# A change to a kernel

A Trainium2 kernel in raw Bass. Each change is traced through the code before it is run; then its result is given, and at the end why.

## The inputs

From the reference program:

~~~python
kernel_name = 'mk_conv_attn_hybrid_d4_conv_nchw128_r4_ca248a'
~~~

The reference program's inputs, by name, type and shape:

~~~text
x: float32 [16, 32, 16, 16]
L0_conv_A: float32 [16, 16]
L0_conv_Bm: float32 [16, 64]
L0_conv_Cm: float32 [64, 16]
L0_conv_D: float32 [64]
L0_conv_W_in: float32 [64, 32]
L0_conv_b_in: float32 [64]
L0_conv_W_out: float32 [32, 64]
L0_conv_b_out: float32 [32]
L0_conv_gamma: float32 [32]
L0_conv_beta: float32 [32]
L1_conv_w1: float32 [16, 32]
L1_conv_b1: float32 [16]
L1_conv_a1: float32 []
L1_conv_w2: float32 [16, 32]
L1_conv_b2: float32 [16]
L1_conv_a2: float32 []
L1_conv_wa: float32 [32, 32]
L1_conv_ba: float32 [32]
L1_conv_aa: float32 []
L2_attn_wq: float32 [32, 32]
L2_attn_wk: float32 [32, 32]
L2_attn_wv: float32 [32, 32]
L2_attn_wo: float32 [32, 32]
L2_attn_lora_A_q: float32 [8, 32]
L2_attn_lora_B_q: float32 [32, 8]
L2_attn_lora_A_k: float32 [8, 32]
L2_attn_lora_B_k: float32 [32, 8]
L2_attn_lora_A_v: float32 [8, 32]
L2_attn_lora_B_v: float32 [32, 8]
L2_ffn_W: float32 [32, 32]
L2_ffn_V: float32 [32, 32]
L2_ffn_gamma: float32 [32]
L2_ffn_beta: float32 [32]
L3_attn_fwd_in_proj: float32 [32, 164]
L3_attn_fwd_conv_w: float32 [96, 4]
L3_attn_fwd_conv_b: float32 [96]
L3_attn_fwd_A_log: float32 [4]
L3_attn_fwd_dt_bias: float32 [4]
L3_attn_fwd_D: float32 [4]
L3_attn_fwd_norm_w: float32 [64]
L3_attn_fwd_out_proj: float32 [64, 32]
L3_attn_bwd_in_proj: float32 [32, 164]
L3_attn_bwd_conv_w: float32 [96, 4]
L3_attn_bwd_conv_b: float32 [96]
L3_attn_bwd_A_log: float32 [4]
L3_attn_bwd_dt_bias: float32 [4]
L3_attn_bwd_D: float32 [4]
L3_attn_bwd_norm_w: float32 [64]
L3_attn_bwd_out_proj: float32 [64, 32]
L3_ffn_ffn_w1: float32 [33, 19, 32, 128]
L3_ffn_ffn_b1: float32 [33, 19, 128]
L3_ffn_ffn_w2: float32 [33, 19, 128, 32]
L3_ffn_ffn_b2: float32 [33, 19, 32]
L3_ffn_wq: float32 [33, 19, 32, 32]
L3_ffn_wk: float32 [33, 19, 32, 32]
L3_ffn_wv: float32 [33, 19, 32, 32]
L3_ffn_wo: float32 [33, 19, 32, 32]
L3_ffn_attn_mask: bool [33, 19]
L3_ffn_ffn_mask: bool [33, 19]
~~~

## The kernel

This version passes the check below. Parts that the changes do not touch are left out, as marked.

~~~python
from contextlib import ExitStack
import numpy as np
import concourse.bass as bass
from concourse import mybir
ALU = mybir.AluOpType
ACT = mybir.ActivationFunctionType
F32 = mybir.dt.float32
BF16 = mybir.dt.bfloat16
U32 = mybir.dt.uint32
I32 = mybir.dt.int32
AX = mybir.AxisListType.X
P = 128
B, C, T = 16, 32, 256
G = P // C
J = B // G
N = J * T
HALF = N // 2
# ... lines 18 to 24 left out
NB, NOPS, HID = 33, 19, 128
ARENA = 31232
STATES = B * (T + 1)
# ... lines 28 to 32 left out
assert np.prod(STEPS) >= NB
# ... lines 34 to 66 left out
def hybrid_block(nc, x, weights, consts, w1, w2_biases, wq, wk, wv, wo, attn_mask, ffn_mask, out):
    with ExitStack() as ctx:
        def sb(name, shape, dt=F32):
            return ctx.enter_context(nc.sbuf_tensor(name, shape, dt))
        class Signals(dict):
            def __missing__(self, what):
                self[what] = ctx.enter_context(nc.semaphore("s_" + what.replace(" ", "_")))
                return self[what]
        s = Signals()
        class Chain:
            def __init__(self, eng, sem):
                self.eng, self.sem, self.n = eng, sem, 0
            def __call__(self, ins):
                self.n += 1
                ins.then_inc(self.sem, 1)
                self.eng.wait_ge(self.sem, self.n)
        ps = ctx.enter_context(nc.psum_tensor("ps", [P, 8, HALF], F32))
        wsb = sb("wsb", [P, NW])
        csb = sb("csb", [P, NC], BF16)
# ... lines 86 to 91 left out
        def CB_pair(first, second):
            assert CCOL[first][0] + CCOL[first][1] == CCOL[second][0]
            return csb[:, CCOL[first][0]:CCOL[second][0] + CCOL[second][1]]
        def banks(a, b):
            return ps[:, a:b, :].rearrange("p a b -> p (a b)")
        X = sb("X", [P, N])
        xc = sb("xc", [P, N])
        sq = sb("sq", [P, N])
        sigma = sb("sigma", [P, J * TT * G])
        xn = sb("xn", [P, N])
        u_w = sb("u_w", [P, P])
        g1 = sb("g1", [P, P])
        g2 = sb("g2", [P, P])
        d_wout = sb("d_wout", [E2, P])
        z_b = sb("z_b", [E2, 1])
        u_b = sb("u_b", [P, 1])
        o_b = sb("o_b", [P, 1])
        bn6 = sb("bn6", [P, J, 6])
        mv = sb("mv", [P, J, 2])
        rstd = sb("rstd", [P, J])
        prob = sb("prob", [P, 2, 3 * HALF])
        prob6 = prob[:].rearrange("p a (b c) -> p (a b) c", c=HALF)
        oat = sb("oat", [P, N])
        lora = sb("lora", [P, 3, P])
        den = sb("den", [P, N])
        vt = sb("vt", [P, J * TT, P])
        arena = sb("arena", [P, ARENA])
        states = arena[:, ARENA - STATES:].rearrange("p (g j t) -> p g j t", g=G, j=J)
        class Arena:
            def __init__(self):
                self.at = 0
            def __call__(self, *dims):
                n = int(np.prod(dims))
                v = arena[:, self.at:self.at + n]
                self.at += n
                assert self.at <= ARENA - STATES
# ... lines 128 to 131 left out
        at = Arena()
        pr = at(3, N)
        pm = at(3, N)
# ... lines 135 to 137 left out
        at = Arena()
        wqkv = sb("wqkv", [P, 3, P])
        wrot = sb("wrot", [P, 2, P])
        qk = at(2, N)
        qrs = at(N)
# ... lines 143 to 145 left out
        nm = sb("nm", [P, 2, P], BF16)
        fst = sb("fst", [P, 8])
        at = Arena()
# ... lines 149 to 154 left out
        bp = at(N)
        cp = at(N)
# ... lines 157 to 166 left out
        c3 = sb("c3", [P, J, T + 1], BF16)
        by_token = sb("by_token", [P, HEADS * N], BF16)
        low = lambda t: t.bitcast(BF16).rearrange("p (a n) -> p a n", n=N)
        key_side = ((low(xc[:]), low(sq[:])), (low(den[:]), low(vt[:].rearrange("p a b -> p (a b)"))))
        prob_flat = prob[:].rearrange("p a b -> p (a b)")
        query_side = (by_token[:].rearrange("p (h n) -> p h n", h=HEADS), low(prob_flat[:, 0:2 * N]))
        projected = prob_flat[:, 2 * N:3 * N]
        xr = x.rearrange("(j g) c h w -> (g c) j (h w)", g=G)
        Xj = X[:].rearrange("p (j t) -> p j t", j=J)
        def halves(t):
            return [t[:, h * HALF:(h + 1) * HALF] for h in range(2)]
        def norm_tensor(pe, n):
            for h in range(2):
                pe.wait_ge(s["X ready"], n + 1)
                nc.tensor.matmul(ps[:, h, :], W("centre"), halves(X)[h], start=True, stop=True).then_inc(s["centred"], 1)
            for h in range(2):
                pe.wait_ge(s["squares"], 2 * n + h + 1)
                nc.tensor.matmul(ps[:, 6 + h, :], W("block"), halves(sq)[h], start=True, stop=True).then_inc(s["variance"], 1)
        def norm_vector(dve, n):
            for h in range(2):
                dve.wait_ge(s["1/sigma"], 2 * n + h + 1)
                nc.vector.tensor_tensor(halves(xn)[h], halves(sq)[h], ps[:, h, :], ALU.mult).then_inc(s["normalised"], 1)
        def norm_scalar(act, n):
            if n in (0, 3):
                act.preload_act_table_set(EXP_LN)
            for h in range(2):
                act.wait_ge(s["centred"], 2 * n + h + 1)
                nc.scalar.activation(halves(sq)[h], ps[:, h, :], ACT.Square, scale=C ** -0.5).then_inc(s["squares"], 1)
            for h in range(2):
                act.wait_ge(s["variance"], 2 * n + h + 1)
                nc.scalar.activation(halves(sq)[h], ps[:, 6 + h, :], ACT.Ln, bias=W("eps")).then_inc(s["log variance"], 1)
                act.wait_ge(s["log variance"], 2 * n + h + 1)
                nc.scalar.activation(halves(sq)[h], halves(sq)[h], ACT.Exp, scale=-0.5).then_inc(s["1/sigma"], 1)
        xnj = xn[:].rearrange("p (j t) -> p j t", j=J)
# ... lines 201 to 243 left out
        def add_bank_out(dve, n, k):
            dve.wait_ge(s["bank out"], BANKS * n + k + 1)
            cols = Xj[:, :, STEP_BANK * k:STEP_BANK * (k + 1)]
            return nc.vector.tensor_tensor(cols, cols, ps[:, k, 0:P].rearrange("p (j t) -> p j t", j=J), ALU.add)
        def gate(dve, link, d, j):
            dve.wait_ge(s["M products"], 3 * B * d + 12 * (j + 1))
            link(nc.vector.scalar_tensor_tensor(yg[:, j, :], xf[:, j, :], W(("fwd", "bwd")[d] + "_D"), ps[:, 6 + j % 2, :],
                                                ALU.mult, ALU.add))
            dve.wait_ge(s["M z"], 4 * (d + 1))
            nc.vector.tensor_tensor(yg[:, j, :], yg[:, j, :], zf[:, j, :], ALU.mult).then_inc(s["M y"], 1)
        def decay_part(link, d, part):
            rows, dst = cs[ROWS * d:ROWS * (d + 1), :, :], c3[ROWS * part:ROWS * (part + 1), :, :]
            link(nc.vector.tensor_copy(dst, rows))
            if part < 2:
                link(nc.vector.tensor_tensor(rows, rows, dst, ALU.subtract))
        def decay_operand(d, k):
            sums = c3[:, :, 1 - d:1 - d + T]
            if k < G:
                return nc.vector.tensor_scalar(key_side[d][k // 2][:, k % 2, :].rearrange("p (j t) -> p j t", j=J), sums,
                                               W("key_rows")[:, k:k + 1], W("query_ones")[:, k:k + 1], ALU.mult, ALU.add)
            h = k - G
            return nc.vector.tensor_scalar(query_side[d][:, h, :].rearrange("p (j t) -> p j t", j=J), sums,
                                           W("query_rows")[:, h:h + 1], W("key_minus_ones")[:, h:h + 1], ALU.mult, ALU.add)
        at = Arena()
        arriving = at(HID + C + 2)
# ... lines 269 to 274 stand in the diff
        rq = at(2, N)
        rkz = at(G, J, T)
        rmb = at(J * TT * G)
        h0 = sb("h0", [C, C])
        best = sb("best", [1, 8])
        op_at = sb("op_at", [1, 8], U32)
        masks = at(2 * NB * NOPS)[0:1, :].bitcast(I32).rearrange("p (m e) -> p m e", m=2)
        scratch = prob[0:1].rearrange("p a b -> p (a b)")
        following = scratch[:, 0:(NB + 1) * NOPS * 3].rearrange("p (n o w) -> p n o w", n=NB + 1, w=3)
# ... lines 284 to 292 stand in the diff
            after = [eng.alloc_register(r) for r in ("next_block", "next_attention_mask", "next_ffn_mask")] if pick is not None else []
            for r in after:
                eng.reg_mov(r, 0)
            eng.wait_ge(s["op picked"], 1)
            eng.reg_load(op, op_at[0:1, 0:1])
            eng.reg_load([at, use_a, use_f], acting[0:1, bass.ds(nc.s_assert_within(eng.snap(op), 0, NOPS - 1) * 3, 3)])
            def look(to):
# ... lines 300 to 331 stand in the diff
        def _(sp):
            sp.dma_start(Xj, xr).then_inc(s["x loaded"], 16)
            l0 = COL["L1_w1T"][0]
            sp.dma_start(wsb[:, 0:l0], weights[:, 0:l0]).then_inc(s["L0 weights loaded"], 16)
            sp.dma_start(wsb[:, l0:], weights[:, l0:]).then_inc(s["weights loaded"], 16)
            sp.dma_start(csb[:], consts).then_inc(s["consts loaded"], 16)
            sp.dma_start(masks[:, 0, :], attn_mask.rearrange("(a n) o -> a (n o)", a=1)).then_inc(s["masks loaded"], 16)
            sp.dma_start(masks[:, 1, :], ffn_mask.rearrange("(a n) o -> a (n o)", a=1)).then_inc(s["masks loaded"], 16)
            sp.wait_ge(s["M weights"], 1)
            sp.wait_ge(s["normalised"], 8)
            for i in range(K):
# ... lines 343 to 365 stand in the diff
            pe.wait_ge(s["L0 weights loaded"], 16)
            nc.tensor.matmul(ps[:, 4, 0:P], W("L0_W_in", E2), W("L0_BmT", E2), start=True, stop=True)
            nc.tensor.matmul(ps[:, 4, P:2 * P], W("L0_Cm", E2), W("L0_W_outT", E2), start=True, stop=True)
            nc.tensor.matmul(ps[0:E2, 5, 0:1], W("L0_W_inT", C), W("L0_beta", C), start=True, stop=True).then_inc(s["L0 folds"], 1)
            pe.wait_ge(s["L0 z bias"], 1)
# ... lines 371 to 374 left out
            pe.wait_ge(s["L0 weights"], 1)
# ... lines 376 to 378 left out
            for h in range(2):
                nc.tensor.matmul(ps[:, 6 + h, :], g2[:], halves(xn)[h], start=True, stop=True).then_inc(s["L0 skip"], 1)
            recur_tensor(pe, 0, NS, u_w[:], W("L0_AT", NS)[:, 0:NS], g1[0:NS, 0:C])
            pe.wait_ge(s["weights loaded"], 16)
# ... lines 383 to 386 left out
            for i, w in enumerate(("L1_w2T", "L1_w1T", "L1_waT")):
                for h in range(2):
                    nc.tensor.matmul(ps[:, 2 * i + h, :], W(w), halves(xn)[h], start=True, stop=True).then_inc(s["L1 proj"], 1)
# ... lines 390 to 430 left out
            pe.wait_ge(s["L2 weights"], 1)
            pe.wait_ge(s["normalised"], 4)
            for i, w in enumerate((wqkv[:, 1, :], wrot[:, 1, :], wqkv[:, 0, :], wrot[:, 0, :])):
                for h in range(2):
                    mm = nc.tensor.matmul(ps[:, 2 * i + h, :], w, halves(xn)[h], start=True, stop=True)
                mm.then_inc(s["L2 proj"], 1)
            pe.wait_ge(s["L2 rotated"], 1)
            for jt in range(J * TT):
                mm = nc.tensor.matmul(ps[:, jt // 4, (jt % 4) * P:(jt % 4 + 1) * P], xn[:, jt * P:(jt + 1) * P], wqkv[:, 2, :],
# ... lines 440 to 445 left out
            for u in range(UNITS + 5):
                if u < UNITS:
# ... lines 448 to 454 left out
                    if part == 0:
                        nc.tensor.matmul(bank, CB("identb"), CB("mask_above").unsqueeze(1).to_broadcast([P, HEADS, P]),
# ... lines 457 to 460 left out
                    else:
# ... lines 462 to 464 left out
                        mm = nc.tensor.matmul(bank.rearrange("p (h k) -> p h k", h=2)[:, :, P:T], CB("identb"),
                                              CB("mask_above").unsqueeze(1).to_broadcast([P, 2, P]), start=False, stop=True)
# ... lines 467 to 496 left out
            for h in range(2):
                nc.tensor.matmul(ps[:, 4 + h, :], W("F_WT"), halves(xn)[h], start=True, stop=True).then_inc(s["F proj"], 1)
# ... lines 499 to 506 left out
            for h in range(2):
                mm = nc.tensor.matmul(ps[0:2 * ROWS, 4 + h, :], W("M_dtW"), halves(xn)[h], start=True, stop=True)
# ... lines 509 to 517 left out
            def project_z(d):
                for gp in range(2):
                    for h in range(2):
                        nc.tensor.matmul(ps[:, 2 * gp + h, :], W(("fwd", "bwd")[d] + "_z")[:, gp * P:(gp + 1) * P], halves(xn)[h],
# ... lines 522 to 541 left out
            pe.wait_ge(s["M weights"], 1)
# ... lines 543 to 550 left out
            for d in range(2):
# ... lines 552 to 583 left out
                for n in range(3 * B + 4):
                    if n < 3 * B:
# ... lines 586 to 588 left out
                        count = 3 * B * d + n
                        if count >= 4:
                            pe.wait_ge(s["M decay"], count - 3)
                        diag = st_ == tt_
                        if diag:
                            nc.tensor.matmul(ps[:, n % 4, :], CB("identb"),
                                             CB("mask_below" if d == 0 else "mask_above").unsqueeze(1).to_broadcast([P, HEADS, P]),
# ... lines 596 to 612 left out
                    if n >= 5 and n % 2 == 1:
# ... lines 614 to 617 left out
                        first = part == (0 if tt_ == 0 else 1 + d)
# ... lines 619 to 623 left out
                        for i in range(2):
                            for one in range(2):
                                g = (b + one) % G
                                for pair in range(2):
                                    h = 2 * pair + i
                                    rows = slice(E2 * one + C * pair, E2 * one + C * (pair + 1))
                                    mm = nc.tensor.matmul(ps[rows, 6 + j % 2, c0:c0 + P], xdt[:, j * TT + st_, g, h, :],
                                                          gram[:, (m + one) % 6, h * P:(h + 1) * P],
                                                          start=(first and i == 0), stop=(last and i == 1))
# ... lines 633 to 635 left out
                        project_last(0)
            pe.wait_ge(s["M gram"], 6 * B)
            for j in range(1, J):
                project_last(j)
            for h in range(2):
                pe.wait_ge(s["X halves"], h + 1)
# ... lines 642 to 648 stand in the diff
                    for h in range(2):
                        mm = nc.tensor.matmul(ps[:, 2 * m + h, :], wbd[:, m, :], halves(xn)[h], start=True, stop=True)
                    mm.then_inc(s["R proj"], 1)
                pe.wait_ge(s["R copied"], n * 3 + 3)
                for jt in range(J * TT):
                    mm = nc.tensor.matmul(ps[:, 6 + jt // 4, (jt % 4) * P:(jt % 4 + 1) * P], oat[:, jt * P:(jt + 1) * P],
# ... lines 655 to 671 left out
                for b in range(B + 1):
                    if b < B:
# ... lines 674 to 676 left out
                        for kt in range(TT):
                            nc.tensor.matmul(ps[:, b % 4, kt * T:(kt + 1) * T], rkz[:, g, j, kt * P:(kt + 1) * P], q[:, j, :],
                                             start=(kt == 0), stop=False)
                            for qt in range(TT):
                                row = (j * TT + qt) * G + g
                                for part in range(2):
                                    c0 = kt * T + qt * P
                                    mm = nc.tensor.matmul(ps[:, b % 4, c0:c0 + P],
                                                          CB("identb", rows)[:, row:row + 1].to_broadcast([rows, P]),
# ... lines 686 to 694 left out
                                             start=(kt == 0), stop=(kt == TT - 1))
                            mm = nc.tensor.matmul(ps[C * g:C * g + C, 6 + j // 2, cols], W("ones32"), pk,
                                                  start=(kt == 0), stop=(kt == TT - 1))
                        mm.then_inc(s["R pv"], 1)
                pe.wait_ge(s["R attended"], n + 1)
                for h in range(2):
# ... lines 701 to 707 stand in the diff
                nc.tensor.matmul(ps[0:1, 7, P:P + C], token_hidden, w2s, start=True, stop=False)
                nc.tensor.matmul(ps[0:1, 7, P:P + C], b2s, W("ident")[:, 0:C], start=False, stop=True).then_inc(s["R first out"], 1)
                pe.wait_ge(s["normalised"], 10)
                for k in range(2 * G):
                    h, rows = k // G, slice(C * (k % G), C * (k % G) + C)
                    if k == 2 * G - 1:
                        pe.wait_ge(s["op picked"], step + 1)
                    nc.tensor.matmul(ps[:, k, :], w1s[rows, :], halves(xn)[h][rows, :], start=True, stop=True)\
                        .then_inc(s["R hidden"], 1)
                for h in range(2):
                    for name in ("R relu scalar", "R relu vector"):
                        pe.wait_ge(s[name], n * 4 + (2 * h + 2))
                    for g in range(G):
                        nc.tensor.matmul(ps[C * g:C * g + C, h, :], w2s, hidden[:, G * h + g, :], start=True, stop=True)\
                            .then_inc(s["R ffn out"], 1)
            routed("tensor", pe, attention, feed_forward)
        @block.scalar
        def _(act):
# ... lines 726 to 795 left out
            act.wait_ge(s["M dt steps"], 1)
# ... lines 797 to 807 left out
            def sigmas(d):
                for h in range(2):
                    act.wait_ge(s["M mean squares"], 2 * d + h + 1)
                    nc.scalar.activation(halves(oat)[h], halves(oat)[h] if d == 0 else ps[:, 4 + h, :], ACT.Ln, bias=W("eps"))\
                        .then_inc(s["M log"], 1)
                    act.wait_ge(s["M log"], 2 * d + h + 1)
                    nc.scalar.activation(halves(oat)[h], halves(oat)[h], ACT.Exp, scale=-0.5).then_inc(s["M sigma"], 1)
# ... lines 815 to 824 left out
            for d in range(2):
# ... lines 826 to 837 left out
                if d == 1:
                    for h in range(2):
                        act.wait_ge(s["M mean squares"], h + 1)
                        nc.scalar.activation(halves(oat)[h], ps[:, 4 + h, :], ACT.Copy).then_inc(s["M mean squares saved"], 1)
# ... lines 842 to 848 left out
                for n in range(3 * B):
                    count = 3 * B * d + n
                    act.wait_ge(s["M exponent"], count + 1)
                    if count >= 3:
                        act.wait_ge(s["M gram"], count - 2)
# ... lines 854 to 866 left out
                sigma_last(j)
            for h in range(2):
                act.wait_ge(s["centred"], 8 + h + 1)
                nc.scalar.activation(halves(sq)[h], ps[:, h, :], ACT.Square, scale=C ** -0.5).then_inc(s["squares"], 1)
                act.wait_ge(s["variance"], 8 + h + 1)
# ... lines 872 to 878 stand in the diff
                act.wait_ge(s["R values turned"], n + 1)
                nc.scalar.activation(vt[:].rearrange("p a b -> p (a b)"), banks(6, 8), ACT.Copy).then_inc(s["R values by token"], 1)
                for b in range(B):
                    act.wait_ge(s["R scores T"], n * B + (b + 1))
# ... lines 883 to 889 stand in the diff
                    act.wait_ge(s["R hidden"], n * 8 + (k + 1))
                    nc.scalar.activation(hidden[:, k, :], ps[:, k, :], ACT.Relu, bias=b1s).then_inc(s["R relu scalar"], 1)
            routed("scalar", act, attention, feed_forward)
        @block.vector
        def _(dve):
            link = Chain(dve, s["vector step"])
            dve.wait_ge(s["x loaded"], 16)
            nc.vector.memset(states[:, :, :, 0:1], 0.0).then_inc(s["X ready"], 1)
            dve.wait_ge(s["L0 weights loaded"], 16)
            nc.vector.tensor_scalar(d_wout[:], W("L0_W_outT", E2), W("L0_D", E2), None, ALU.mult).then_inc(s["L0 d_wout"], 1)
            dve.wait_ge(s["L0 folds"], 1)
            nc.vector.tensor_tensor(z_b[:], W("L0_b_in", E2), ps[0:E2, 5, 0:1], ALU.add).then_inc(s["L0 d_wout"], 1)
# ... lines 902 to 907 left out
            nc.vector.tensor_tensor(o_b[:], W("L0_b_out"), ps[:, 5, 1:2], ALU.add).then_inc(s["L0 weights"], 1)
            norm_vector(dve, 0)
            def bias_bank(k):
                dve.wait_ge(s["bank filled"], fills(0, k, G))
                nc.vector.tensor_scalar(ps[0:NS, k, :], ps[0:NS, k, :], u_b[0:NS], None, ALU.add).then_inc(s["bank biased"], 1)
            bias_bank(0)
            for h in range(2):
                dve.wait_ge(s["L0 skip"], h + 1)
                nc.vector.scalar_tensor_tensor(halves(X)[h], ps[:, 6 + h, :], o_b[:], halves(X)[h], ALU.add, ALU.add)\
                    .then_inc(s["L0 skip added"], 1)
            dve.wait_ge(s["L0 skip added"], 2)
            bias_bank(1)
            dve.wait_ge(s["masks loaded"], 32)
# ... lines 921 to 935 stand in the diff
                    add_bank_out(dve, 0, k - 1)
                if 0 < k < BANKS - 1:
                    bias_bank(k + 1)
            link(add_bank_out(dve, 0, BANKS - 1))
            for j in range(J):
                ins = nc.vector.bn_stats(bn6[:, j, :], Xj[:, j, :])
            link(ins)
# ... lines 943 to 946 left out
            link(nc.vector.tensor_copy(lora[:].rearrange("p a b -> p (a b)"), ps[:, 0, 0:3 * P]))
            dve.wait_ge(s["gn sigma"], 1)
            for j in range(J):
                ins = nc.vector.tensor_scalar(xn[:, j * T:(j + 1) * T], Xj[:, j, :], mv[:, j, 0:1], rstd[:, j:j + 1],
                                              ALU.subtract, ALU.mult)
            ins.then_inc(s["gn done"], 1)
            for i, w in enumerate("qkv"):
                link(nc.vector.scalar_tensor_tensor(wqkv[:, i, :], lora[:, i, :], 2.0,
                                                    W("block"), ALU.mult, ALU.mult))
                link(nc.vector.tensor_tensor(wqkv[:, i, :], wqkv[:, i, :], W(f"L2_w{w}T"), ALU.add))
# ... lines 957 to 961 left out
            ins.then_inc(s["L2 weights"], 1)
            def prelu(i, slope):
                dve.wait_ge(s["L1 biased"], i + 1)
                link(nc.vector.tensor_scalar(pm[:, i, :], pr[:, i, :], 0.0, W(slope), ALU.min, ALU.mult))
                nc.vector.scalar_tensor_tensor(pm[:, i, :], pr[:, i, :], 0.0, pm[:, i, :], ALU.max, ALU.add)\
# ... lines 967 to 974 left out
            for b in range(B + 1):
                if b < B:
# ... lines 977 to 979 left out
                    link(nc.vector.reduce_max(softmax1[:, b % 3, 0, :], ps[:, b % 3, :].rearrange("p (q k) -> p q k", q=TT), AX))
                    nc.vector.tensor_scalar(softmax1[:, b % 3, 1, :], softmax1[:, b % 3, 0, :], -1.0, None, ALU.mult)\
                        .then_inc(s["L1 minus max"], 1)
                if b >= 1:
                    v = b - 1
                    dve.wait_ge(s["L1 exp"], v + 1)
                    link(nc.vector.reciprocal(softmax1[:, v % 3, 3, :], softmax1[:, v % 3, 2, :]))
                    rows = by_query1[:, v % 3, :].rearrange("p (q k) -> p q k", q=TT)
                    nc.vector.tensor_tensor(rows, rows, softmax1[:, v % 3, 3, :].unsqueeze(2).to_broadcast([P, TT, T]), ALU.mult)\
                        .then_inc(s["L1 probabilities"], 1)
            for h in range(2):
                dve.wait_ge(s["L1 pv"], J // 2 * (h + 1))
                ins = nc.vector.tensor_tensor(halves(X)[h], halves(X)[h], ps[:, 6 + h, :], ALU.add)
            ins.then_inc(s["X ready"], 1)
            norm_vector(dve, 1)
            for i in range(2):
                dve.wait_ge(s["L2 proj"], 2 * i + 2)
                angle = [W(t).unsqueeze(1).to_broadcast([P, J, T]) for t in ("cos", "sin")]
# ... lines 998 to 1000 left out
                link(nc.vector.tensor_tensor(qrs.rearrange("p (j t) -> p j t", j=J), angle[1], bank[1], ALU.mult))
                ins = nc.vector.tensor_tensor(dst, dst, qrs, ALU.add)
# ... lines 1003 to 1010 left out
            for u in range(UNITS + 6):
# ... lines 1012 to 1015 left out
                if u < UNITS:
# ... lines 1017 to 1020 left out
                    link(nc.vector.reduce_max(softmax[:, u % 3, 0, 0:heads], ps[:, u % 3, :].rearrange("p (h k) -> p h k", h=heads), AX))
                    nc.vector.tensor_scalar(softmax[:, u % 3, 1, 0:heads], softmax[:, u % 3, 0, 0:heads], -HD ** -0.5, None, ALU.mult)\
                        .then_inc(s["L2 minus max"], 1)
                if u >= 1 and u - 1 < UNITS:
# ... lines 1025 to 1027 left out
                    link(nc.vector.reciprocal(softmax[:, v % 3, 3, 0:heads], softmax[:, v % 3, 2, 0:heads]))
                    rows = by_query[:, v % 3, :].rearrange("p (h k) -> p h k", h=heads)
                    nc.vector.tensor_tensor(rows, rows, softmax[:, v % 3, 3, 0:heads].unsqueeze(2)
                                            .to_broadcast([P, heads, HALF // heads]), ALU.mult).then_inc(s["L2 probabilities"], 1)
# ... lines 1032 to 1037 left out
                if u >= 8 and (u - 8) % 3 == 0:
                    b = (u - 8) // 3
                    dve.wait_ge(s["L2 out"], b + 1)
                    rows = X[C * (b % G):C * (b % G) + C, (b // G) * T:(b // G + 1) * T]
                    ins = nc.vector.tensor_tensor(rows, rows, ps[C * (b % G):C * (b % G) + C, 6 + b % 2, T:2 * T], ALU.add)
                    ins.then_inc(s["L2 added"] if b < B - 1 else s["X ready"], 1)
# ... lines 1044 to 1047 left out
            link(ins)
            link(nc.vector.bn_aggr(fst[:, 0:2], bn6[:, 0:2, :].rearrange("p a b -> p (a b)")))
            nc.vector.scalar_tensor_tensor(fst[:, 1:2], fst[:, 0:1], fst[:, 0:1], fst[:, 1:2], ALU.mult, ALU.add)\
                .then_inc(s["F row stats"], 1)
            dve.wait_ge(s["F stats"], 1)
            link(nc.vector.tensor_copy(fst[:, 2:4], ps[:, 6, 0:2]))
            link(nc.vector.tensor_tensor(fst[:, 4:5], fst[:, 2:3], fst[:, 2:3], ALU.mult))
            nc.vector.tensor_tensor(fst[:, 3:4], fst[:, 3:4], fst[:, 4:5], ALU.subtract).then_inc(s["F variance"], 1)
            dve.wait_ge(s["F sigma"], 1)
            link(nc.vector.tensor_tensor(fst[:, 5:6], fst[:, 3:4], W("F_gamma"), ALU.mult))
            link(nc.vector.tensor_tensor(fst[:, 6:7], fst[:, 2:3], fst[:, 5:6], ALU.mult))
            link(nc.vector.tensor_tensor(fst[:, 6:7], W("F_beta"), fst[:, 6:7], ALU.subtract))
            for tc in range(TT):
                cols = slice(tc * P, (tc + 1) * P)
                nc.vector.tensor_scalar(xn[:].rearrange("p (j t) -> p j t", j=J)[:, :, cols],
                                        banks(4, 6).rearrange("p (j t) -> p j t", j=J)[:, :, cols], fst[:, 5:6], fst[:, 6:7],
                                        ALU.mult, ALU.add).then_inc(s["F input"], 1)
            nc.vector.memset(wbc.rearrange("p a b c -> p (a b c)"), 0.0)
            nc.vector.memset(xs[:, :, :, 0:K - 1], 0.0)
            link(nc.vector.memset(xs[:, :, :, T:T + K - 1], 0.0))
# ... lines 1068 to 1074 left out
            ins.then_inc(s["M weights"], 1)
            for k in range(BANKS):
                ins = add_bank_out(dve, 1, k)
            ins.then_inc(s["X ready"], 1)
# ... lines 1079 to 1081 left out
            link(nc.vector.tensor_scalar(drow[0:rows, 0, :], ps[0:rows, 4:6, :].rearrange("p a b -> p (a b)"),
                                         W("M_dt_bias", rows), None, ALU.add))
            nc.vector.scalar_tensor_tensor(drow[0:rows, 1, :], drow[0:rows, 0, :], -1.0, drow[0:rows, 0, :], ALU.mult, ALU.min)\
                .then_inc(s["M dt steps"], 1)
            dve.wait_ge(s["M dt log"], 1)
            nc.vector.scalar_tensor_tensor(drow[0:rows, 3, :], drow[0:rows, 0, :], 0.0, drow[0:rows, 1, :], ALU.max, ALU.add)\
# ... lines 1088 to 1092 left out
            link(nc.vector.tensor_scalar(drow[0:rows, 2, :], drow[0:rows, 3, :], fst[0:rows, 4:5], W("M_sign", rows),
                                         ALU.mult, ALU.mult))
            for j in range(J):
                ins = nc.vector.tensor_tensor_scan(cs[0:rows, j, 1:T + 1], drow[0:rows, 1, 0:T], drow[0:rows, 2, j * T:(j + 1) * T],
                                                   0.0, ALU.mult, ALU.add)
            link(ins)
            for part in range(3):
                decay_part(link, 0, part)
# ... lines 1101 to 1103 left out
            def add_last(j):
# ... lines 1105 to 1107 left out
                link(nc.vector.tensor_tensor(oat[:, cols], oat[:, cols], ps[:, LAST_OUT[j], 0:T], ALU.mult))
                ins = nc.vector.tensor_tensor(X[:, cols], X[:, cols], oat[:, cols], ALU.add)
                if j % 2 == 1:
                    ins.then_inc(s["X halves"], 1)
            for d, name in enumerate(("fwd", "bwd")):
# ... lines 1113 to 1116 left out
                def times_dt(q):
                    dve.wait_ge(s["M x turned"], 4 * d + q + 1)
                    for i in range(2):
                        ins = nc.vector.tensor_tensor(
# ... lines 1121 to 1124 left out
                            [:, :, d * ROWS // 2:d * ROWS // 2 + 2 * G, i:i + 1].to_broadcast([P, 2, 2 * G, PH]), ALU.mult)
# ... lines 1126 to 1135 left out
                for n in range(3 * B):
                    count = 3 * B * d + n
                    dve.wait_ge(s["M CB"], 3 * B // 4 * d + n // 4 + 1)
                    dve.wait_ge(s["M decay"], count + 1)
                    if count >= 6:
                        dve.wait_ge(s["M products"], count - 5)
                    nc.vector.tensor_tensor(gram[:, n % 6, :].rearrange("p (h t) -> p h t", h=HEADS),
                                            decay[:, n % 3, :].rearrange("p (h t) -> p h t", h=HEADS),
                                            ps[:, 4 + n // 4 % 2, (n % 4) * P:(n % 4 + 1) * P].unsqueeze(1).to_broadcast([P, HEADS, P]),
# ... lines 1145 to 1149 left out
                    if n % 12 == 6 and n > 12:
                        gate(dve, link, d, n // 12 - 1)
                    if d == 0 and n in (6, 9, 12):
                        decay_part(link, 1, n // 3 - 2)
# ... lines 1154 to 1157 left out
                    if d == 1 and n % 12 == 8:
                        dve.wait_ge(s["M sigma"], 2)
                        cols = slice((n // 12) * T, (n // 12 + 1) * T)
                        link(nc.vector.tensor_tensor(projected[:, cols], projected[:, cols], oat[:, cols], ALU.mult))
                        ins = nc.vector.tensor_tensor(X[:, cols], X[:, cols], projected[:, cols], ALU.add)
# ... lines 1163 to 1166 left out
                gate(dve, link, d, J - 1)
            for j in range(1, J):
                add_last(j)
            def normalise(h):
                dve.wait_ge(s["1/sigma"], 8 + h + 1)
                nc.vector.tensor_tensor(halves(xn)[h], halves(sq)[h], ps[:, h, :], ALU.mult).then_inc(s["normalised"], 1)
            picks = s["first of tokens"]
            def pick(n):
                nc.vector.transpose(h0[:], xn[0:C, 0:C]).then_inc(picks, 1)
                dve.wait_ge(picks, n * 3 + 1)
                dve.sem_inc(s["vector pick step"], 1)
                nc.vector.max(best[:], h0[0:1, 0:NOPS]).then_inc(picks, 1)
                dve.wait_ge(picks, n * 3 + 2)
                dve.sem_inc(s["vector pick step"], 1)
# ... lines 1181 to 1187 stand in the diff
                                                  w4[:, m, :].unsqueeze(1).to_broadcast([P, G, C]),
                                                  W("block").rearrange("p (g c) -> p g c", g=G), ALU.mult)
                ins.then_inc(s["R attention weights spread"], 1)
                dve.wait_ge(s["R copied"], n * 3 + 2)
                for g in range(G):
                    ins = nc.vector.tensor_scalar(rkz[:, g, :, :].rearrange("p j t -> p (j t)"), rq[:, 1, :],
                                                  W("group_mask")[:, g:g + 1], None, ALU.mult)
                ins.then_inc(s["R keys"], 1)
                for b in range(B):
                    j, g = b // G, b % G
                    dve.wait_ge(s["R scores"], n * B + (b + 1))
                    nc.vector.reduce_max(rmb.rearrange("p (j q g) -> p j q g", j=J, q=TT)[:, j, :, g],
                                         ps[:, b % 4, :].rearrange("p (q k) -> p q k", q=TT), AX).then_inc(s["R max"], 1)
                dve.wait_ge(s["R max rows"], n + 1)
                rows = J * TT * G
                nc.vector.tensor_copy(rnm[:, 0, :], ps[0:rows, 4, 0:P]).then_inc(s["R max parts"], 1)
                dve.wait_ge(s["R max parts"], n * 2 + 1)
                nc.vector.tensor_tensor(rnm[:, 1, :], ps[0:rows, 4, 0:P], rnm[:, 0, :], ALU.subtract).then_inc(s["R max parts"], 1)
                for h in range(2):
                    dve.wait_ge(s["R pv"], n * B + B // 2 * (h + 1))
                    cols = slice(h * HALF, (h + 1) * HALF)
                    nc.vector.reciprocal(den[:, cols], banks(6, 8)[:, cols]).then_inc(s["R reciprocal"], 1)
                    dve.wait_ge(s["R reciprocal"], n * 2 + (h + 1))
                    ins = nc.vector.tensor_tensor(oat[:, cols], den[:, cols], banks(4, 6)[:, cols], ALU.mult)
                ins.then_inc(s["R attended"], 1)
# ... lines 1213 to 1226 stand in the diff
                    nc.vector.tensor_scalar(hidden[:, k, :], ps[:, k, :], b1s, 0.0, ALU.add, ALU.max)\
                        .then_inc(s["R relu vector"], 1)
                def out_half(h):
                    dve.wait_ge(s["R ffn out"], n * 8 + 4 * (h + 1))
                    nc.vector.tensor_scalar(halves(xn)[h], ps[:, h, :], b2s, None, ALU.add).then_inc(s["R ffn written"], 1)
                relu(1)
                relu(3)
                relu(5)
                relu(7)
                look()
                out_half(0)
                out_half(1)
                dve.wait_ge(s["R ffn written"], n * 2 + 2)
            dve.sem_inc(s["R weights taken"], 1)
            normalise(0)
            dve.wait_ge(s["normalised"], 9)
# ... lines 1243 to 1251 stand in the diff
        out[C * g:C * g + w.shape[0], C * g:C * g + w.shape[1]] = w
    return out
def _slots(v):
    out = np.zeros(v.shape[:-1] + (G, C), np.float32)
    out[..., :, :v.shape[-1]] = v[..., None, :]
    return out.reshape(v.shape[:-1] + (P,))
def _pack(a):
    w = np.zeros((P, NW), np.float32)
    def put(name, v):
        at, width = COL[name]
# ... lines 1262 to 1293 left out
    for n in ("w1", "w2", "wa"):
# ... lines 1295 to 1348 left out
        at, width = CCOL[name]
# ... lines 1350 to 1359 left out
def kernel(**inputs):
# ... lines 1361 to 1364 left out
    arrays = {
        "x": np.ascontiguousarray(a["x"]),
        "weights": _pack(a),
        "consts": _pack_consts(mybir.dt.np(BF16)),
        "w1": a["L3_ffn_ffn_w1"],
        "w2_biases": np.concatenate([a["L3_ffn_ffn_w2"], a["L3_ffn_ffn_b1"][..., None], np.tile(a["L3_ffn_ffn_b2"], G)[..., None]], -1),
# ... lines 1371 to 1378 left out
~~~

## The check

Each version is built for the chip and then run in the instruction-level simulator with its race detector on. The run must end, and the outputs must be finite and agree with the reference within bounds. A version can fail by a data race, a semaphore race, a deadlock, NaN or inf, wrong values, a read of memory that it has not written, or a refusal by the build. The simulator fills memory that was never written with NaN and refuses most reads of bytes that still belong to an earlier tile. The race detector takes semaphore waits and drains, with what follows from them, as order. Queue order serves between TensorE's matmuls and transposes, except in the row-tile case below; on another engine it does not order a compute instruction's write after an earlier compute instruction's read, whatever the distance. It also counts as data races, when nothing orders them, two engines on one PSUM bank and 32-partition quadrant, reads included; two matmuls from different row tiles of one tiling mode into one bank and quadrant; and two Pool instructions in which different Q7 cores both read or both write the same 16 partitions, the cores being counted from each operand's start partition. A wait on an engine's compute instruction covers its earlier compute instructions. Most reads of SBUF or PSUM bytes last written under another tensor's name are refused, padding included.

## Change 1, to the kernel above

~~~diff
--- before.py
+++ after.py
@@ -269,6 +269,7 @@
         expert = at(HID + C + 2)
         w1s, w2s, b1s, b2s = expert[:, 0:HID], expert[:, HID:HID + C], expert[:, HID + C:HID + C + 1], expert[:, HID + C + 1:]
         token_hidden = at(1)
+        total = at(N)
         w4 = at(4, C)
         wbd = at(4, P)
         hidden = at(2 * G, HALF)
@@ -284,9 +285,12 @@
         idle = scratch[:, (NB + 1) * NOPS * 3:(NB + 1) * NOPS * 3 + NB * NOPS].rearrange("p (n o) -> p n o", n=NB)
         carried = sb("carried", [1, NOPS, 3])
         acting = sb("acting", [1, (NB + 1) * NOPS * 3], I32)
+        candidates = sb("candidates", [1, NOPS], I32)
+        first_experts = arena[:, ARENA - STATES:ARENA - STATES + NOPS * (HID + C + 2)].rearrange("p (o w) -> p o w", o=NOPS)
+        by_flat = lambda w: w.rearrange("n o c d -> (n o) c d")
         rnm = nm[0:J * TT * G]
-        def routed(name, eng, attention, feed_forward, pick=None):
-            count = [eng.alloc_register(f"n_{what}") for what in ("pick", "attention", "ffn")]
+        def routed(name, eng, attention, feed_forward, pick=None, add_up=None):
+            count = [eng.alloc_register(f"n_{what}") for what in ("pick", "attention", "ffn", "fetched")]
             for r in count:
                 eng.reg_mov(r, 0)
             op, at, use_a, use_f = (eng.alloc_register(r) for r in ("op", "block", "attention_mask", "ffn_mask"))
@@ -300,32 +304,42 @@
                 eng.wait_ge(s["op picked"], eng.snap(count[0]) + 1)
                 eng.sem_inc(s[name + " saw the pick"], 1)
                 eng.reg_load(op, op_at[0:1, 0:1])
-                entry = nc.s_assert_within(eng.snap(at) * NOPS + NOPS + eng.snap(op), 0, (NB + 1) * NOPS - 1)
+                entry = nc.s_assert_within(eng.snap(at) + eng.snap(op), 0, (NB + 1) * NOPS - 1)
                 eng.reg_load(to, acting[0:1, bass.ds(entry * 3, 3)])
-            def step():
-                i = nc.s_assert_within(eng.snap(at), 0, NB - 1)
-                o = nc.s_assert_within(eng.snap(op), 0, NOPS - 1)
+            def step(initial=False):
+                flat = nc.s_assert_within(eng.snap(at) + eng.snap(op) - NOPS, 0, NB * NOPS - 1)
                 with eng.If_ne(use_a, 0):
-                    attention(i, o, eng.snap(count[1]))
+                    attention(flat, eng.snap(count[1]))
                     eng.reg_add(count[1], count[1], 1)
                 eng.reg_add(count[0], count[0], 1)
                 with eng.If_ne(use_f, 0):
+                    if initial:
+                        source = nc.s_assert_within(eng.snap(op), 0, NOPS - 1)
+                    else:
+                        source = None
                     if pick is not None:
-                        feed_forward(i, o, eng.snap(count[2]), eng.snap(count[0]), lambda: look(after))
+                        feed_forward(flat, eng.snap(count[2]), eng.snap(count[0]), eng.snap(count[3]), source, lambda: look(after))
                     else:
-                        feed_forward(i, o, eng.snap(count[2]), eng.snap(count[0]))
+                        feed_forward(flat, eng.snap(count[2]), eng.snap(count[0]), eng.snap(count[3]), source)
                     eng.reg_add(count[2], count[2], 1)
+                    if not initial:
+                        eng.reg_add(count[3], count[3], 1)
                 if pick is not None:
                     with eng.If_eq(use_f, 0):
                         pick(eng.snap(count[0]))
                         look(after)
                     for to, r in zip((at, use_a, use_f), after):
                         eng.reg_mov(to, r)
+                    add_up()
                 else:
                     look([at, use_a, use_f])
+            limit = (NB + 1) * NOPS
+            with eng.If_lt(at, limit):
+                step(initial=True)
             outer, middle, inner = STEPS
-            with eng.Fori(0, outer), eng.If_lt(at, NB), eng.Fori(0, middle), eng.If_lt(at, NB), eng.Fori(0, inner), eng.If_lt(at, NB):
+            with eng.Fori(0, outer), eng.If_lt(at, limit), eng.Fori(0, middle), eng.If_lt(at, limit), eng.Fori(0, inner), eng.If_lt(at, limit):
                 step()
+            return count[0]
         M_BLOCKS = (((0, 0), (0, 1), (1, 1)), ((0, 0), (1, 0), (1, 1)))
         block = ctx.enter_context(nc.Block())
         @block.sync
@@ -343,23 +357,34 @@
                 for g in range(G):
                     sp.dma_start(xs[C * i:C * i + C, :, g, K - 1 - i:K - 1 - i + T],
                                  xn[C * g:C * g + C, :].rearrange("p (j t) -> p j t", j=J)).then_inc(s["M stack"], 16)
+            sp.wait_ge(s["candidates ready"], 1)
+            at = sp.alloc_register("candidate")
+            for o in range(NOPS):
+                sp.reg_load(at, candidates[0:1, o:o + 1])
+                flat = nc.s_assert_within(sp.snap(at) + (o - NOPS), 0, NB * NOPS - 1)
+                sp.dma_start(first_experts[:, o, 0:HID], by_flat(w1)[bass.ds(flat, 1), :, :]
+                             .to_broadcast([G, C, HID])).then_inc(s["first experts"], 16)
+                sp.dma_start(first_experts[:, o, HID:], by_flat(w2_biases)[bass.ds(flat, 1), :, :]
+                             .rearrange("a c d -> (a c) d")).then_inc(s["first experts"], 16)
             sp.wait_ge(s["normalised"], 9)
-            def attention(i, op, n):
+            def attention(flat, n):
                 for m, w in enumerate((wq, wk, wv, wo)):
-                    sp.dma_start(w4[:, m, :], w[bass.ds(i, 1), bass.ds(op, 1), :, :].rearrange("a b c d -> (a b) c d")
+                    sp.dma_start(w4[:, m, :], by_flat(w)[bass.ds(flat, 1), :, :]
                                  .to_broadcast([G, C, C])).then_inc(s["R attention weights"], 16)
-            def feed_forward(i, op, n, step):
-                at = (bass.ds(i, 1), bass.ds(op, 1))
-                sp.wait_ge(s["R weights taken"], n + 1)
-                sp.dma_start(arriving[:, 0:HID], w1[at[0], at[1], :, :].rearrange("a b c d -> (a b) c d").to_broadcast([G, C, HID]))\
-                    .then_inc(s["R weights"], 16)
-                sp.dma_start(arriving[:, HID:], w2_biases[at[0], at[1], :, :].rearrange("a b c d -> (a b c) d"))\
-                    .then_inc(s["R weights"], 16)
-            routed("sync", sp, attention, feed_forward)
+            def feed_forward(flat, n, step, fetched, source):
+                if source is not None:
+                    sp.sem_inc(s["sync read the first pick"], 1)
+                if source is None:
+                    sp.wait_ge(s["R weights taken"], n + 1)
+                    sp.dma_start(arriving[:, 0:HID], by_flat(w1)[bass.ds(flat, 1), :, :]
+                                 .to_broadcast([G, C, HID])).then_inc(s["R weights"], 16)
+                    sp.dma_start(arriving[:, HID:], by_flat(w2_biases)[bass.ds(flat, 1), :, :]
+                                 .rearrange("a c d -> (a c) d")).then_inc(s["R weights"], 16)
+            steps = routed("sync", sp, attention, feed_forward)
             for h in range(2):
-                sp.wait_ge(s["X final"], h + 1)
-                sp.dma_start(out.rearrange("(j g) c h w -> (g c) j (h w)", g=G)[:, 2 * h:2 * h + 2, :], Xj[:, 2 * h:2 * h + 2, :])\
-                    .then_inc(s["stored"], 16)
+                sp.wait_ge(s["R sum"], sp.snap(steps) * 2 + (h + 1))
+                sp.dma_start(out.rearrange("(j g) c h w -> (g c) j (h w)", g=G)[:, 2 * h:2 * h + 2, :],
+                             total.rearrange("p (j t) -> p j t", j=J)[:, 2 * h:2 * h + 2, :]).then_inc(s["stored"], 16)
             sp.wait_ge(s["stored"], 32)
         @block.tensor
         def _(pe):
@@ -642,7 +667,7 @@
                 nc.tensor.matmul(ps[:, h, :], W("centre"), halves(X)[h], start=True, stop=True).then_inc(s["centred"], 1)
                 pe.wait_ge(s["squares"], 8 + h + 1)
                 nc.tensor.matmul(ps[:, 6 + h, :], W("block"), halves(sq)[h], start=True, stop=True).then_inc(s["variance"], 1)
-            def attention(i, op, n):
+            def attention(flat, n):
                 pe.wait_ge(s["normalised"], 10)
                 pe.wait_ge(s["R attention weights spread"], n + 1)
                 for m in range(3):
@@ -701,7 +726,7 @@
                     mm = nc.tensor.matmul(ps[:, h, :], wbd[:, 3, :], halves(oat)[h], start=True, stop=True)
                 mm.then_inc(s["R attention out"], 1)
                 pe.wait_ge(s["R attention written"], n + 1)
-            def feed_forward(i, op, n, step):
+            def feed_forward(flat, n, step, fetched, source):
                 pe.wait_ge(s["R weights taken"], n + 2)
                 nc.tensor.matmul(ps[:, 7, 0:1], w1s[0:C, :], xn[0:C, 0:1], start=True, stop=True).then_inc(s["R first hidden"], 1)
                 pe.wait_ge(s["R first relu"], n + 1)
@@ -872,7 +897,7 @@
                 nc.scalar.activation(halves(sq)[h], ps[:, 6 + h, :], ACT.Ln, bias=W("eps")).then_inc(s["log variance"], 1)
                 act.wait_ge(s["log variance"], 8 + h + 1)
                 nc.scalar.activation(halves(sq)[h], halves(sq)[h], ACT.Exp, scale=-0.5).then_inc(s["1/sigma"], 1)
-            def attention(i, op, n):
+            def attention(flat, n):
                 for m, dst in enumerate((rq[:, 0, :], rq[:, 1, :], oat[:])):
                     act.wait_ge(s["R proj"], n * 3 + (m + 1))
                     nc.scalar.activation(dst, banks(2 * m, 2 * m + 2), ACT.Copy).then_inc(s["R copied"], 1)
@@ -883,7 +908,7 @@
                     if b >= 2:
                         act.wait_ge(s["R pv"], n * B + (b - 1))
                     nc.scalar.activation(prob[:, b % 2, 0:HALF], ps[:, b % 4, :], ACT.Exp, scale=C ** -0.5).then_inc(s["R exp"], 1)
-            def feed_forward(i, op, n, step):
+            def feed_forward(flat, n, step, fetched, source):
                 act.wait_ge(s["R first hidden"], n + 1)
                 nc.scalar.activation(token_hidden, ps[:, 7, 0:1], ACT.Relu, bias=b1s).then_inc(s["R first relu"], 1)
                 for k in range(0, 2 * G, 2):
@@ -921,15 +946,16 @@
             tables = [masks[:, m, :].rearrange("p (n o) -> p n o", n=NB) for m in range(2)]
             link(nc.vector.tensor_tensor(idle, tables[0], tables[1], ALU.max))
             for i in range(NB):
-                nc.vector.tensor_scalar(following[:, i, :, 0], idle[:, i, :], float(i), None, ALU.mult)
+                nc.vector.tensor_scalar(following[:, i, :, 0], idle[:, i, :], float((i + 1) * NOPS), None, ALU.mult)
             for m in range(2):
                 nc.vector.tensor_copy(following[:, 0:NB, :, 1 + m], tables[m])
             nc.vector.memset(following[:, NB, :, 1:3], 0.0)
-            link(nc.vector.memset(following[:, NB, :, 0], float(NB)))
+            link(nc.vector.memset(following[:, NB, :, 0], float((NB + 1) * NOPS)))
             link(nc.vector.tensor_scalar(idle, idle, -1.0, 1.0, ALU.mult, ALU.add))
             for i in reversed(range(NB)):
                 link(nc.vector.tensor_tensor(carried[:], following[:, i + 1], idle[:, i, :].unsqueeze(2).to_broadcast([1, NOPS, 3]), ALU.mult))
                 link(nc.vector.tensor_tensor(following[:, i], following[:, i], carried[:], ALU.add))
+            nc.vector.tensor_scalar(candidates[:], following[:, 0, :, 0], float(NB * NOPS), None, ALU.min).then_inc(s["candidates ready"], 1)
             link(nc.vector.tensor_copy(acting[:], following.rearrange("p n o w -> p (n o w)")))
             for k in range(BANKS):
                 if k > 0:
@@ -1181,7 +1207,7 @@
                 nc.vector.max_index(op_at[:], best[:], h0[0:1, 0:NOPS]).then_inc(picks, 1)
                 dve.wait_ge(picks, n * 3 + 3)
                 nc.vector.memset(h0[0:1, 0:1], 0.0).then_inc(s["op picked"], 1)
-            def attention(i, op, n):
+            def attention(flat, n):
                 dve.wait_ge(s["R attention weights"], n * 64 + 64)
                 for m in range(4):
                     ins = nc.vector.tensor_tensor(wbd[:, m, :].rearrange("p (g c) -> p g c", g=G),
@@ -1213,14 +1239,21 @@
                 dve.wait_ge(s["R attention out"], n + 1)
                 nc.vector.tensor_copy(xn[:], banks(0, 2)).then_inc(s["R attention written"], 1)
                 dve.wait_ge(s["R attention written"], n + 1)
-            def feed_forward(i, op, n, step, look):
-                dve.wait_ge(s["R weights"], n * 32 + 32)
-                nc.vector.tensor_copy(expert, arriving).then_inc(s["R weights taken"], 1)
+            def feed_forward(flat, n, step, fetched, source, look):
+                if source is None:
+                    dve.wait_ge(s["R weights"], fetched * 32 + 32)
+                    nc.vector.tensor_copy(expert, arriving).then_inc(s["R weights taken"], 1)
+                else:
+                    dve.wait_ge(s["first experts"], 32 * NOPS)
+                    nc.vector.tensor_copy(expert, first_experts[:, bass.ds(source, 1), :].rearrange("p a w -> p (a w)"))\
+                        .then_inc(s["R weights taken"], 1)
                 dve.wait_ge(s["R first out"], n + 1)
                 dve.sem_inc(s["vector pick step"], 1)
                 nc.vector.max(best[:], ps[0:1, 7, P:P + NOPS]).then_inc(picks, 3)
                 dve.wait_ge(picks, step * 3 + 3)
                 dve.sem_inc(s["vector pick step"], 1)
+                if source is not None:
+                    dve.wait_ge(s["sync read the first pick"], 1)
                 nc.vector.max_index(op_at[:], best[:], ps[0:1, 7, P:P + NOPS]).then_inc(s["op picked"], 1)
                 def relu(k):
                     dve.wait_ge(s["R hidden"], n * 8 + (k + 1))
@@ -1243,9 +1276,11 @@
             pick(0)
             normalise(1)
             dve.wait_ge(s["normalised"], 10)
-            routed("vector", dve, attention, feed_forward, pick)
-            for h in range(2):
-                nc.vector.tensor_tensor(halves(X)[h], halves(X)[h], halves(xn)[h], ALU.add).then_inc(s["X final"], 1)
+            def add_up():
+                for h in range(2):
+                    nc.vector.tensor_tensor(halves(total)[h], halves(X)[h], halves(xn)[h], ALU.add).then_inc(s["R sum"], 1)
+            add_up()
+            routed("vector", dve, attention, feed_forward, pick, add_up)
 def _grouped(w):
     out = np.zeros((P, P), np.float32)
     for g in range(G):
~~~

### Trace

1. The hunks, in order.
 - Arena: `total = at(N)` goes in after `token_hidden`, so `w4`, `wbd`, `hidden`, `rq`, `rkz`, `rmb` and `masks` move up 1024 columns.
 - New `candidates` (19 I32), `first_experts` over the `states` tail, and `by_flat`. `routed` gains a fourth counter and `add_up`.
 - `look`/`step`: `at` becomes a pre-multiplied row; a peeled `step(initial=True)`; `limit`; `count[0]` is returned.
 - Sync: 38 prefetch DMAs on "first experts", flat weight indices, a "sync read the first pick" increment, and an output taken from `total` on "R sum".
 - Tensor and scalar: signatures only.
 - Vector: table values, `candidates`, a two-way expert copy, one new wait, and `add_up`.

2. Arena size. Columns are 162 + 162 + 1 + 1024 + 512 + 512 + 4096 + 2048 + 4096 + 32 + 1254 = 13899, with `w4` at 4·32 = 128 and not 512. Corrected: 162 + 162 + 1 + 1024 + 128 + 512 + 4096 + 2048 + 4096 + 32 = 12261 is where `masks` starts, and it ends at 13515. The limit is 31232 − 4112 = 27120. The only new allocation is 76 bytes of `candidates`.

3. Does the moved `masks` meet another phase? It is loaded at the start and read by vector after "masks loaded" 32, while L0 is still running. Later L1 work uses `xn` produced by vector after "gn done", which is behind these reads and several `link` waits. The printed L0 lines use no arena columns besides `states`. The omitted arena names cannot be placed, but they belong to later phases.

4. Table arithmetic. `following[i]` holds `(i + 1) * NOPS` when active, else row i+1; the sentinel is 34·19 = 646. At the start, `acting[op*3]` reads row 0. If block 0 is active, `at` = 19, flat = 19 + op − 19 = op, and the next entry is 19 + op, row 1. For block 5, `at` = 114, flat = 95 + op, and the next row is 6. For block 32, `at` = 627, flat = 608 + op ≤ 626, and entry ≤ 645. Then `at` = 646 stops `If_lt(at, limit)`. All values are exact in fp32. The peeled step plus at least 33 loop trips covers every block.

5. `candidates`. `ALU.min` with 627 keeps 627 + o − 19 ≤ 626 for an operation with no active block; the minimum is 19 + 0 − 19 = 0. The preceding `link` makes `following` final. The write increments "candidates ready", and sync waits 1 before `reg_load`. The read of `following` in `prob` is covered by the next `link`, since a wait on an engine's compute instruction covers its earlier compute instructions.

6. May the prefetch overwrite `states` too early? Size is 19·162 = 3078 of 4112 columns. Sync has passed "normalised" 8, the second half of the fourth norm. That norm needs the "X ready" that follows `add_bank_out(dve, 1, k)` for all banks, and those wait "bank out" of the second recurrence. `states` serves recurrences 0 and 1, and the other arenas stop below 27120. The writes come after the last reader, and no later printed line touches `states`.

7. Shapes of the prefetch. `by_flat(w1)` gives [627, 32, 128]; one row broadcast to [4, 32, 128] fills 128 partitions by 128 columns. `w2_biases` gives [627, 128, 34]; one row fills 128 by 34. Together 162 columns per slot are written. Several DMAs share one semaphore, and the Trainium skill (DMA page) says an intermediate value does not tell what has landed. Vector waits `32 * NOPS` = 608, which is 38·16, the full total. The vector copy's slot comes from `source`, snapped before `look` reloads `op`.

8. Weight counters. Case one, the first step has a feed-forward: "R weights taken" goes 1 to 2 by the copy, and tensor waits n + 2 = 2. The next feed-forward has n = 1, fetched = 0: sync waits 2, adds 32 to "R weights", and vector waits 32. Later n = 5, fetched = 4: sync waits 6 and vector waits 160, five pairs of 16. Case two, attention only first: n = 0, fetched = 0; sync waits 1 and vector waits 32. Both `count[2]` and `count[3]` advance identically on every engine.

9. Does removing the first `arriving` fetch leave sync's `op_at` read unordered against the next `max_index`? Formerly vector's wait on "R weights" followed sync's read. In the peeled feed-forward, `sp.sem_inc(s["sync read the first pick"], 1)` follows `reg_load(op, ...)`, and vector waits 1 before `max_index`. The increment and wait sit under the same `use_f` condition. Tensor and scalar reads are ordered through "R first hidden", "R first relu" and "R first out". An attention-only first step waits on sync's attention DMAs before `pick`. No blocking edge runs back: sync needs only "normalised" 9 and its own DMA issue before that increment.

10. `add_up` inputs. The first call follows `dve.wait_ge(s["normalised"], 10)`, which also covers earlier X writes. After attention the vector has waited "R attention written"; after feed-forward, `n * 2 + 2` on "R ffn written". So `xn` is complete at each call.

11. Can a later `xn` or `total` write race with the previous `add_up`? Queue order would not order a write after a read on vector. In feed-forward, `max` increments `picks` by 3 and vector waits `step * 3 + 3` before `out_half`; that `max` is behind the earlier `add_up`. In attention, vector waits "R max parts" on its own later instruction before writing `xn`. `pick` waits on `picks` before the next `add_up`. These waits cover both the reads and the earlier `total` writes.

12. `total` first write. Columns 325 to 1349 held earlier-phase data. Vector has waited "1/sigma" 10, whose chain goes through scalar and tensor after their mixer work. All are one tensor name, `arena`.

13. Output. With s steps, "R sum" ends at 2 + 2s. Sync waits 2s + 1 and 2s + 2: the last `add_up`'s halves. With s = 0 the waits are 1 and 2, met by the first call. With s = 33 they are 67 and 68. Earlier totals are never stored, and nothing overwrites the final one. The result X + xn matches the removed in-place sum.

14. Build matters. Nineteen `sp.snap(at)` calls and a second copy of each body raise register use; the printed lines do not show the builder's limit. Three more semaphores net are added against the 256 the Trainium skill gives per core on its overview page, of which some are reserved.

15. Weighing: no certain fault emerged. The riskiest access is `max_index` on `op_at` in the peeled step, closed by `dve.wait_ge(s["sync read the first pick"], 1)`; next is the overlay on `states`, closed by "normalised" 8. The forecast is a pass, with the remaining doubt in registers and omitted lines.

Verdict before the run: it passes the check (chance of passing: 80 in 100).

### Result

The version passed the check.

## Why change 1 passed

A near version failed with a data race:

~~~text
RaceCondition: Single-core race (core 0)
WRITE(op_at) without proper synchronization with prior op READ(op_at) which is SP_sequencer instruction #165, but this WRITE is only synchronized with SP_sequencer instructions through #162.
Prior Instruction I-501 :  SP TensorLoad wait:S[s_op_picked]>=1 out=[R[SP_op]] in=[dt.uint32@op_at_set:[[8, 1], [1, 1]]] 
Current Instruction I-9162 : DVE MaxIndex out=[dt.uint32@op_at_set:[[8, 1], [1, 8]]] in=[dt.float32@best_set:[[8, 1], [1, 8]], dt.float32@ps_set+3712:[[4096, 1], [1, 19]]]  update:S[s_op_picked]++1
~~~

From that version to this one:

~~~diff
--- before.py
+++ after.py
@@ -373,4 +373,6 @@
                                  .to_broadcast([G, C, C])).then_inc(s["R attention weights"], 16)
             def feed_forward(flat, n, step, fetched, source):
+                if source is not None:
+                    sp.sem_inc(s["sync read the first pick"], 1)
                 if source is None:
                     sp.wait_ge(s["R weights taken"], n + 1)
@@ -381,5 +383,5 @@
             steps = routed("sync", sp, attention, feed_forward)
             for h in range(2):
-                sp.wait_ge(s["R sum"], sp.snap(steps) * 2 + (h + 3))
+                sp.wait_ge(s["R sum"], sp.snap(steps) * 2 + (h + 1))
                 sp.dma_start(out.rearrange("(j g) c h w -> (g c) j (h w)", g=G)[:, 2 * h:2 * h + 2, :],
                              total.rearrange("p (j t) -> p j t", j=J)[:, 2 * h:2 * h + 2, :]).then_inc(s["stored"], 16)
@@ -1251,4 +1253,6 @@
                 dve.wait_ge(picks, step * 3 + 3)
                 dve.sem_inc(s["vector pick step"], 1)
+                if source is not None:
+                    dve.wait_ge(s["sync read the first pick"], 1)
                 nc.vector.max_index(op_at[:], best[:], ps[0:1, 7, P:P + NOPS]).then_inc(s["op picked"], 1)
                 def relu(k):
~~~

It could most easily have broken at `op_at`. Previously sync loaded `op`, then issued the `arriving` DMAs, and vector's `dve.wait_ge(s["R weights"], n * 32 + 32)` came before `max_index`, so it ordered sync's load ahead of the overwrite. In the peeled step with a feed-forward, that fetch is gone and vector waits "first experts" at `32 * NOPS`, for DMAs sync issues before it reads the pick.

The added handshake restores the order: `sp.sem_inc(s["sync read the first pick"], 1)` follows `eng.reg_load(op, op_at[0:1, 0:1])` on sync, and vector waits for 1 just before `max_index`. Both ends sit under `source is not None`.

The near version lacked both lines. It also waited for "R sum" at `(h + 3)`, a separate difference that the message does not report. Its message names the pair: SP TensorLoad I-501 reading `op_at` and DVE MaxIndex I-9162 writing it, with vector synchronized through SP instruction #162 while the read is #165. #162 is likely part of the prefetch sequence.

The deciding rule, from the message and the check, is that a write needs a synchronized path from the other engine's earlier read. In later feed-forwards the "R weights" wait still supplies it; in an attention step, "R attention weights" does.

On a chip. No chip run of this version is shown, and a pass in the simulator leaves that open.

The trace in hindsight. The forecast was right. Step 9 decided it: it named the removed fetch, the read it had ordered and the wait replacing it. Two details are false. Step 9 says sync "needs only" "normalised" 9 and its own DMA issue; sync also waits "candidates ready" 1 and "op picked" 1, both incremented earlier by vector, so no cycle follows. Step 3 says `xn` is produced "after "gn done""; those writes follow "gn sigma" and their last one increments "gn done". Step 2's 13899 is corrected there to 13515. Steps 3 and 6 rest partly on left-out arena and recurrence lines. The pass settles step 14's register doubt for the build, and in the simulator the `states` overlay and moved `masks`.

To carry over. When a peeled first iteration drops a fetch, check which other engine's read the wait on that fetch had ordered before a later overwrite, and whether a replacement increment follows that read.
